# A change to a kernel

A Trainium2 kernel in Tile for eight cores. Each change is traced through the code before it is run; then its result is given, and at the end why.

## The reference

~~~python
import numpy as np
import jax
import jax.numpy as jnp
def _softmax(x, axis=-1):
    return jax.nn.softmax(x, axis=axis)
def _gelu(x):
    return jax.nn.gelu(x, approximate=True)
def _silu(x):
    return jax.nn.silu(x)
def _sigmoid(x):
    return jax.nn.sigmoid(x)
def _layernorm(x, axis=-1, eps=1e-05):
    m = jnp.mean(x, axis=axis, keepdims=True)
    v = jnp.var(x, axis=axis, keepdims=True)
    return (x - m) / jnp.sqrt(v + eps)
def _scatter_add(tgt, idx, src, axis=0):
    return tgt.at[idx].add(src)
def _segment_sum(src, seg, n):
    return jax.ops.segment_sum(src, seg, n)
kernel_name = 'mk_prb_d1_jaxref_r2_24aaca'
def setup_float32(seed: int=0):
    np.random.seed(seed)
    _w = jnp.asarray
    def _L0_attn_setup():
        import jax, jax.numpy as jnp
        import numpy as np
        EMB = 512
        HEADS = 16
        HEAD_DIM = EMB // HEADS
        key = jax.random.key(0)
        ks = jax.random.split(key, 5)
        B, N = (2, 1024)
        x = jax.random.normal(ks[0], (B, N, EMB), dtype=jnp.float32)
        lim_qkv = 1.0 / np.sqrt(EMB)
        qkv_w = jax.random.uniform(ks[1], (3 * EMB, EMB), minval=-lim_qkv, maxval=lim_qkv, dtype=jnp.float32)
        qkv_b = jax.random.uniform(ks[2], (3 * EMB,), minval=-lim_qkv, maxval=lim_qkv, dtype=jnp.float32)
        proj_w = jax.random.uniform(ks[3], (EMB, EMB), minval=-lim_qkv, maxval=lim_qkv, dtype=jnp.float32)
        proj_b = jax.random.uniform(ks[4], (EMB,), minval=-lim_qkv, maxval=lim_qkv, dtype=jnp.float32)
        return {'x': x, 'qkv_w': qkv_w, 'qkv_b': qkv_b, 'proj_w': proj_w, 'proj_b': proj_b}
    _L0_attn_in = _L0_attn_setup()
    def _L0_ffn_setup():
        import jax, jax.numpy as jnp
        import numpy as np
        TOP_K = 2
        key = jax.random.key(0)
        ks = jax.random.split(key, 6)
        B, S, D, E = (8, 2048, 512, 8)
        s = 1.0 / np.sqrt(D)
        return {'x': jax.random.normal(ks[0], (B, S, D), dtype=jnp.float32), 'Wr': jax.random.normal(ks[1], (D, E), dtype=jnp.float32) * s, 'br': jnp.zeros((E,), dtype=jnp.float32), 'W1': jax.random.normal(ks[2], (E, D, D), dtype=jnp.float32) * s, 'b1': jnp.zeros((E, D), dtype=jnp.float32), 'W2': jax.random.normal(ks[3], (E, D, D), dtype=jnp.float32) * s, 'b2': jnp.zeros((E, D), dtype=jnp.float32)}
    _L0_ffn_in = _L0_ffn_setup()
    _d = {'L0_attn_x': _L0_attn_in['x'], 'L0_attn_qkv_w': _L0_attn_in['qkv_w'], 'L0_attn_qkv_b': _L0_attn_in['qkv_b'], 'L0_attn_proj_w': _L0_attn_in['proj_w'], 'L0_attn_proj_b': _L0_attn_in['proj_b'], 'L0_ffn_Wr': _L0_ffn_in['Wr'], 'L0_ffn_br': _L0_ffn_in['br'], 'L0_ffn_W1': _L0_ffn_in['W1'], 'L0_ffn_b1': _L0_ffn_in['b1'], 'L0_ffn_W2': _L0_ffn_in['W2'], 'L0_ffn_b2': _L0_ffn_in['b2']}
    _x0 = _d['L0_attn_x']
    _d['L0_attn_x'] = jax.random.normal(jax.random.fold_in(jax.random.key(0), 1), (4, 2048, 512), dtype=_x0.dtype)
    del _x0
    return _d
def reference_float32(L0_attn_x, L0_attn_qkv_w, L0_attn_qkv_b, L0_attn_proj_w, L0_attn_proj_b, L0_ffn_Wr, L0_ffn_br, L0_ffn_W1, L0_ffn_b1, L0_ffn_W2, L0_ffn_b2):
    def _L0_attn_ref(x, qkv_w, qkv_b, proj_w, proj_b):
        import jax, jax.numpy as jnp
        import numpy as np
        EMB = 512
        HEADS = 16
        HEAD_DIM = EMB // HEADS
        B, N, C = x.shape
        scale = HEAD_DIM ** (-0.5)
        qkv = jnp.einsum('bnc,dc->bnd', x, qkv_w) + qkv_b
        qkv = qkv.reshape(B, N, 3, HEADS, HEAD_DIM).transpose(2, 0, 3, 1, 4)
        q, k, v = (qkv[0], qkv[1], qkv[2])
        attn = jnp.einsum('bhqd,bhkd->bhqk', q, k) * scale
        attn = jax.nn.softmax(attn, axis=-1)
        out = jnp.einsum('bhqk,bhkd->bhqd', attn, v)
        out = out.transpose(0, 2, 1, 3).reshape(B, N, C)
        return jnp.einsum('bnc,dc->bnd', out, proj_w) + proj_b
    def _L0_ffn_ref(x, Wr, br, W1, b1, W2, b2):
        import jax, jax.numpy as jnp
        import numpy as np
        TOP_K = 2
        k = TOP_K
        scores0 = x[:, 0, :] @ Wr + br
        _, idx = jax.lax.top_k(scores0, k)
        W1g, b1g = (W1[idx], b1[idx])
        W2g, b2g = (W2[idx], b2[idx])
        h = jnp.einsum('bsd,bkde->bkse', x, W1g) + b1g[:, :, None, :]
        h = jax.nn.gelu(h, approximate=False)
        o = jnp.einsum('bkse,bkef->bksf', h, W2g) + b2g[:, :, None, :]
        return jnp.sum(o, axis=1) / k
    x = L0_attn_x
    xn = _layernorm(x, axis=-1)
    x = x + _L0_attn_ref(xn, L0_attn_qkv_w, L0_attn_qkv_b, L0_attn_proj_w, L0_attn_proj_b) + _L0_ffn_ref(xn, L0_ffn_Wr, L0_ffn_br, L0_ffn_W1, L0_ffn_b1, L0_ffn_W2, L0_ffn_b2)
    return x
_drawn_inputs = setup_float32
def setup_float32(seed=0):
    import zlib
    import numpy as np
    out = dict(_drawn_inputs(seed))
    spreads = {'L0_ffn_br': (0.0, 0.1), 'L0_ffn_b1': (0.0, 0.1), 'L0_ffn_b2': (0.0, 0.1)}
    factors = {'L0_attn_qkv_w': 3.531, 'L0_attn_qkv_b': 4.175, 'L0_attn_proj_b': 3.037}
    for name, (base, spread) in spreads.items():
        noise = np.random.default_rng([zlib.crc32(name.encode()), seed]).standard_normal(out[name].shape)
        drawn = base * np.exp(spread * noise) if base else spread * noise
        out[name] = jnp.asarray(drawn.astype(out[name].dtype))
    for name, factor in factors.items():
        out[name] = (out[name] * factor).astype(out[name].dtype)
    return out
def setup_inputs():
    return {k: jnp.asarray(v).astype(jnp.bfloat16) for k, v in setup_float32(0).items()}
def reference(**inputs):
    out = reference_float32(**{k: v.astype(jnp.float32) for k, v in inputs.items()})
    return jax.tree.map(lambda v: v.astype(jnp.bfloat16), out)
~~~

## The kernel

This version passes the check below.

~~~python
import concourse.bass as bass
import concourse.tile as tile
from contextlib import ExitStack
from concourse import masks, mybir
from concourse.replica_groups import get_cc_xor_peer_info
F32 = mybir.dt.float32
BF16 = mybir.dt.bfloat16
I32 = mybir.dt.int32
U32 = mybir.dt.uint32
AF = mybir.ActivationFunctionType
ALU = mybir.AluOpType
AX = mybir.AxisListType
ACT = mybir.EngineType.Activation
PE = mybir.EngineType.PE
DVE = mybir.EngineType.DVE
SP = mybir.EngineType.SP
PSUM = bass.MemoryType.PSUM
D = 512
OWN = 1024
QC = 256
EPS = 1e-5
SCALE = 32 ** -0.5
GAMMA = 70.0
REC_MAX = 1e30
def input_shard_spec():
    return {"L0_attn_x": (("core_a", "core_b"), "hbm", None)}
def kernel(tc: tile.TileContext, ins: dict, outs: list) -> None:
    nc = tc.nc
    ins = {k: v[tuple(slice(None) for _ in v.shape)] for k, v in ins.items()}
    x = ins["L0_attn_x"]
    qkv_w, qkv_b = ins["L0_attn_qkv_w"], ins["L0_attn_qkv_b"]
    proj_w, proj_b = ins["L0_attn_proj_w"], ins["L0_attn_proj_b"]
    Wr, br = ins["L0_ffn_Wr"], ins["L0_ffn_br"]
    W1, b1 = ins["L0_ffn_W1"], ins["L0_ffn_b1"]
    W2, b2 = ins["L0_ffn_W2"], ins["L0_ffn_b2"]
    out = outs[0][:, :, :].flatten_outer_dims()
    with ExitStack() as st:
        st.enter_context(tc.manual_schedule(engines={PE, ACT, DVE, SP}))
        const = st.enter_context(tc.tile_pool(name="const", bufs=1))
        work = st.enter_context(tc.tile_pool(name="work", bufs=2))
        shp = st.enter_context(tc.tile_pool(name="shp", bufs=1))
        qp = st.enter_context(tc.tile_pool(name="qp", bufs=6))
        xt = [const.tile([128, 2, D], BF16, name=f"x{i}") for i in range(4)]
        def load_x(eng, i, t0=0, nt=2):
            src = x[0, i * 256 + t0 * 128:i * 256 + (t0 + nt) * 128, :]
            eng.dma_start(out=xt[i][:, t0:t0 + nt, :], in_=src.rearrange("(t p) d -> p t d", p=128))
        qw_v = qkv_w.rearrange("(b p) d -> p b d", p=128)
        wraw = shp.tile([128, 12, D], BF16, name="wraw", offset=0)
        praw = shp.tile([128, 4, D], BF16, name="praw", offset=12 * 1024)
        KW = 1026
        KT = [const.tile([128, 2, KW], BF16, name=f"KT{g}") for g in range(4)]
        load_x(nc.sync, 0, 0, 1)
        nc.scalar.dma_start(out=wraw[:, 4, :], in_=qw_v[:, 4, :])
        load_x(nc.sync, 0, 1, 1)
        nc.scalar.dma_start(out=wraw[:, 0, :], in_=qw_v[:, 0, :])
        tok = const.tile([128, 2, 4], BF16, name="tok")
        nc.sync.dma_start(out=tok[:, 0], in_=x[0, 0, :].rearrange("(p k) -> p k", k=4))
        for i in range(1, 4):
            load_x(nc.sync, i)
        qb = const.tile([128, 12], BF16, name="qb")
        nc.sync.dma_start(out=qb[:], in_=qkv_b.rearrange("(b p) -> p b", p=128))
        for b in (8, 9):
            nc.sync.dma_start(out=wraw[:, b, :], in_=qw_v[:, b, :])
        epst = const.tile([128, 1], F32, name="epst")
        nc.gpsimd.memset(epst[:], EPS)
        warm = const.tile([128, 1], F32, name="warm")
        nc.scalar.activation(warm[:], epst[:], AF.Sqrt)
        mhalf = const.tile([1, 1], F32, name="mhalf")
        nc.gpsimd.memset(mhalf[:], -0.5)
        ident = const.tile([128, 128], BF16, name="ident")
        masks.make_identity(nc, ident[:])
        wr = const.tile([128, 4, 8], BF16, name="wr")
        nc.sync.dma_start(out=wr[:], in_=Wr.rearrange("(p k) e -> p k e", k=4))
        brr = const.tile([1, 8], BF16, name="brr")
        nc.sync.dma_start(out=brr[:], in_=br.unsqueeze(0))
        half = nc.sync.snap(nc.sync.partition_id() % 2)
        for g in range(1, 4):
            for part in range(3):
                if part < 2 or g > 1:
                    nc.sync.dma_start(out=wraw[:, part * 4 + g, :], in_=qw_v[:, part * 4 + g, :])
        nc.sync.dma_start(out=praw[:], in_=proj_w.rearrange("(b p) d -> p b d", p=128))
        onesb = const.tile([128, 128], BF16, name="onesb")
        nc.gpsimd.memset(onesb[:], 1.0)
        halves = const.tile([128, 32], BF16, name="halves")
        nc.gpsimd.memset(halves[:], 0.5)
        selr = const.tile([128, 128], BF16, name="selr")
        nc.gpsimd.memset(selr[:], 0.0)
        blk = const.tile([128, 128], BF16, name="blk")
        nc.gpsimd.memset(blk[:], 0.0)
        for j in range(4):
            nc.gpsimd.memset(selr[32 * j:32 * j + 1, :], 1.0)
            nc.gpsimd.memset(blk[32 * j:32 * j + 32, 32 * j:32 * j + 32], 1.0)
        sel3 = const.tile([4, 128], BF16, name="sel3")
        nc.gpsimd.memset(sel3[:], 1.0)
        nc.gpsimd.memset(sel3[0:2, :], 2.0)
        qbf = const.tile([128, 8], F32, name="qbf")
        xnT = [const.tile([128, 4, 256], BF16, name=f"xnT{i}") for i in range(4)]
        xn, mvs, st6s, rss, nms = {}, {}, {}, {}, {}
        def ln_bn(i, t):
            if t == 0:
                st6s[i] = lnp.tile([128, 2, 6], F32, name="st6")
                mvs[i] = lnp.tile([128, 2, 2], F32, name="mv")
            nc.vector.bn_stats(st6s[i][:, t, :], xt[i][:, t, :])
        def ln_aggr(i):
            for t in range(2):
                nc.vector.bn_aggr(mvs[i][:, t, :], st6s[i][:, t, :])
        def ln_sqrt(i):
            rss[i] = lnp.tile([128, 2], F32, name="rs")
            nc.scalar.activation(rss[i][:], mvs[i][:, :, 1], AF.Sqrt, bias=epst[:])
        def ln_apply(i, engs):
            nms[i] = lnp.tile([128, 2], F32, name="nm")
            xn[i] = lnp.tile([128, 2, D], BF16, name="xn")
            nc.vector.reciprocal(rss[i][:], rss[i][:])
            nc.vector.scalar_tensor_tensor(nms[i][:], mvs[i][:, :, 0], -1.0, rss[i][:], op0=ALU.mult, op1=ALU.mult)
            for t, eng in enumerate(engs):
                eng.tensor_scalar(xn[i][:, t, :], xt[i][:, t, :], rss[i][:, t:t + 1], nms[i][:, t:t + 1], op0=ALU.mult, op1=ALU.add)
        def transpose_pair(ps, i):
            for t in (1, 0):
                for k in range(4):
                    nc.tensor.transpose(ps[:, k, t * 128:t * 128 + 128], xn[i][:, t, k * 128:k * 128 + 128], ident[:])
            yield
            if i == 3:
                nc.vector.tensor_copy(xnT[i][:], ps)
            else:
                nc.scalar.copy(xnT[i][:], ps)
        wT = const.tile([128, 12, 4, 128], BF16, name="wT")
        pT = const.tile([128, 4, D], BF16, name="pT")
        def w_transpose(ps, blks, cp):
            ps = ps.rearrange("p (j k c) -> p j k c", j=2, k=4)
            for j, b in enumerate(blks):
                for k in range(4):
                    nc.tensor.transpose(ps[:, j, k, :], wraw[:, b, k * 128:k * 128 + 128], ident[:])
            yield
            for j, b in enumerate(blks):
                cp(wT[:, b], ps[:, j])
        def p_transpose(ps, k0):
            ps = ps.rearrange("p (k c) -> p k c", k=2)
            for k in range(2):
                for b in range(4):
                    nc.tensor.transpose(ps[:, k, b * 128:b * 128 + 128], praw[:, b, (k0 + k) * 128:(k0 + k) * 128 + 128], ident[:])
            yield
            nc.vector.tensor_copy(pT[:, k0:k0 + 2, :], ps)
        QT, CR, sqq = {}, {}, {}
        V = [const.tile([128, 2, 2, 4, 2, 128], BF16, name=f"V{g}") for g in range(2)]
        kmx = [const.tile([128, 8], F32, name=f"kmx{g}") for g in range(4)]
        k2 = [const.tile([128, 1], F32, name=f"k2_{g}") for g in range(4)]
        sqk = {}
        def q_proj(ps, c, g):
            for k in range(4):
                nc.tensor.matmul(ps, wT[:, g, k, :], xnT[c][:, k, :], start=k == 0, stop=k == 3)
            yield
            QT[c, g] = qp.tile([128, QC], BF16, name="QT")
            nc.vector.tensor_scalar(QT[c, g][:], ps, qbf[:, g:g + 1], None, op0=ALU.add)
            sqq[c, g] = work.tile([128, QC], BF16, name="sqq", bufs=3)
            nc.vector.tensor_tensor(sqq[c, g][:], QT[c, g][:], QT[c, g][:], op=ALU.mult)
        def q_shift(ps, c, g):
            nc.tensor.matmul(ps, blk[:], sqq[c, g][:], start=True, stop=True)
            yield
            b = work.tile([128, QC], F32, name="qn")
            nc.vector.tensor_scalar(b[:], ps, k2[g][:], None, op0=ALU.mult)
            nc.vector.tensor_scalar(b[:].bitcast(I32), b[:].bitcast(I32), 1, None, op0=ALU.logical_shift_right)
            nc.vector.tensor_scalar(b[:].bitcast(I32), b[:].bitcast(I32), float(0x1FC00100), None, op0=ALU.add)
            CR[c, g] = qp.tile([128, QC], BF16, name="CR")
            nc.vector.tensor_scalar(CR[c, g][:], b[:], -1.01 / SCALE, GAMMA / SCALE, op0=ALU.mult, op1=ALU.add)
        def k_proj(ps, g, i, on_act=False):
            for k in range(4):
                nc.tensor.matmul(ps, wT[:, 4 + g, k, :], xnT[i][:, k, :], start=k == 0, stop=k == 3)
            yield
            dst = KT[g][:, i // 4, (i % 4) * 256:(i % 4) * 256 + 256]
            if on_act:
                nc.scalar.activation(dst, ps, AF.Identity, bias=qbf[:, 4 + g:5 + g])
            else:
                nc.vector.tensor_scalar(dst, ps, qbf[:, 4 + g:5 + g], None, op0=ALU.add)
            if not on_act:
                k_sq(g, i, nc.vector)
        def k_sq(g, i, eng):
            dst = KT[g][:, i // 4, (i % 4) * 256:(i % 4) * 256 + 256]
            sqk[g, i] = work.tile([128, 256], BF16, name="sqk", bufs=4)
            eng.tensor_tensor(sqk[g, i][:], dst, dst, op=ALU.mult)
        def k_norm(ps, g, i):
            nc.tensor.matmul(ps, blk[:], sqk[g, i][:], start=True, stop=True)
            yield
            nc.vector.tensor_reduce(kmx[g][:, i:i + 1], ps, op=ALU.max, axis=AX.X)
            if i == 3:
                nc.vector.tensor_reduce(kf(g, 0), kmx[g][:, 0:4], op=ALU.max, axis=AX.X)
        def kf(g, h):
            return KT[g][:, h, 1024:1026].bitcast(F32)
        rounds = []
        def swap(dst, src):
            with tc.collective(replica_groups=[list(range(8))], shared_outs=[dst], sems=1, alternate_barrier_sems=True) as cc:
                (recv,) = cc.sems
                for arm in tc.SwitchCoreId([mybir.EngineType.Pool], n=128):
                    p = get_cc_xor_peer_info(arm.logical, 1, node_id_4=arm.node_id_4)
                    cc.remote_dma(dst, src, remote_sem=recv, pid=p.peer_pid, routing_id=p.peer_routing_id,
                                  dma_engine_mask=p.peer_dma_mask)
                cc.wait_inc(recv, 16, acquire=[dst])
        def k_share(g):
            swap(KT[g][:, 1, :], KT[g][:, 0, :])
        def v_share(g):
            f = lambda h: V[g // 2][:, h, g % 2].rearrange("p a b c -> p (a b c)")
            swap(f(1), f(0))
        def k_max(g):
            nc.vector.tensor_tensor(k2[g][:], kf(g, 0), kf(g, 1), op=ALU.max)
            nc.vector.tensor_scalar(k2[g][:], k2[g][:], SCALE * SCALE, None, op0=ALU.mult)
        def v_proj(ps, gp, i, on_act=False):
            ps = ps.rearrange("p (t c) -> p t c", t=2)
            w = wT[:, 8 + 2 * gp:10 + 2 * gp].rearrange("p g k c -> p k g c")
            for t in range(2):
                for k in range(4):
                    nc.tensor.matmul(ps[:, t, :].rearrange("p (g c) -> p g c", g=2), xnT[i][:, k, t * 128:t * 128 + 128], w[:, k],
                                     start=k == 0, stop=k == 3)
            yield
            (nc.scalar.copy if on_act else nc.vector.tensor_copy)(V[gp][:, 0, :, i].rearrange("p g t c -> p t g c"), ps.rearrange("p t (g c) -> p t g c", g=2))
        def v_bias(ps):
            for k in range(4):
                nc.tensor.matmul(ps[0:1, :], qb[:, 8 + k:9 + k], pT[:, k, :], start=k == 0, stop=k == 3)
            yield
            nc.vector.tensor_copy(bvr[:], ps[0:1, :])
            nc.sync.dma_start(out=brow[1:2, :], in_=bvr[:])
        def load_token():
            src = tok[:, bass.ds(half, 1), :].rearrange("p o k -> p (o k)")
            nc.sync.dma_start(out=x0d[:], in_=src)
            nc.sync.dma_start(out=x0c[:], in_=src)
            nc.sync.dma_start(out=x0r[:], in_=x0d[:].rearrange("p k -> (p k)").unsqueeze(0))
        x0d = st.enter_context(tc.tile_pool(name="dram", bufs=1, space=bass.MemoryType.DRAM)).tile([128, 4], BF16, name="x0d")
        x0r = const.tile([1, D], BF16, name="x0r")
        x0c = const.tile([128, 4], BF16, name="x0c")
        def routing(ps):
            for k in range(4):
                nc.tensor.matmul(ps[0:1, 0:8], x0c[:, k:k + 1], wr[:, k, :], start=k == 0, stop=k == 3)
            for k in range(4):
                nc.tensor.matmul(ps[0:1, 8:16], onesb[:, 0:1], wr[:, k, :], start=k == 0, stop=k == 3)
            yield
            st6 = const.tile([1, 6], F32, name="r_st")
            mv = const.tile([1, 2], F32, name="r_mv")
            rs = const.tile([1, 1], F32, name="r_rs")
            nc.vector.bn_stats(st6[:], x0r[:])
            nc.vector.bn_aggr(mv[:], st6[:])
            nc.vector.tensor_scalar(mv[:, 1:2], mv[:, 1:2], EPS, None, op0=ALU.add)
            nc.gpsimd.tensor_tensor(rs[:], mv[:, 1:2], mhalf[:], op=ALU.pow)
            d = const.tile([1, 16], F32, name="r_d")
            nc.vector.tensor_copy(d[:], ps[0:1, 0:16])
            t1 = const.tile([1, 8], F32, name="r_t1")
            nc.vector.tensor_scalar(t1[:], d[:, 8:16], mv[:, 0:1], None, op0=ALU.mult)
            nc.vector.tensor_tensor(t1[:], d[:, 0:8], t1[:], op=ALU.subtract)
            nc.vector.tensor_scalar(t1[:], t1[:], rs[:], None, op0=ALU.mult)
            sc = const.tile([1, 8], F32, name="r_sc")
            nc.vector.tensor_tensor(sc[:], t1[:], brr[:], op=ALU.add)
            mx = const.tile([1, 8], F32, name="r_mx")
            ix = const.tile([1, 8], U32, name="r_ix")
            nc.vector.max(mx[:], sc[:])
            nc.vector.max_index(ix[:], mx[:], sc[:])
            load_experts(ix)
        w1t = [const.tile([128, 4, D], BF16, name=f"w1_{e}") for e in range(2)]
        w2t = [const.tile([128, 4, D], BF16, name=f"w2_{e}") for e in range(2)]
        b1t = [const.tile([128, 4], BF16, name=f"b1_{e}") for e in range(2)]
        b1f = [const.tile([128, 4], F32, name=f"b1f_{e}") for e in range(2)]
        brow = const.tile([4, D], BF16, name="brow")
        bvr = const.tile([1, D], BF16, name="bvr")
        def load_experts(ix):
            nc.sync.dma_start(out=brow[0:1, :], in_=proj_b.unsqueeze(0))
            rr = [nc.sync.value_load(ix[0:1, e:e + 1], min_val=0, max_val=7) for e in range(2)]
            for e in range(2):
                nc.sync.dma_start(out=w1t[e][:], in_=W1[bass.ds(rr[e], 1), :, :].rearrange("o (k p) f -> p (o k) f", p=128))
                nc.sync.dma_start(out=b1t[e][:], in_=b1[bass.ds(rr[e], 1), :].rearrange("o (k p) -> p (o k)", p=128))
            for e in range(2):
                nc.sync.dma_start(out=w2t[e][:], in_=W2[bass.ds(rr[e], 1), :, :].rearrange("o (k p) f -> p (o k) f", p=128))
                nc.sync.dma_start(out=brow[2 + e:3 + e, :], in_=b2[bass.ds(rr[e], 1), :])
        HT = [const.tile([128, 2, 2, 4, 128], BF16, name=f"HT{c}") for c in range(4)]
        def ffn1(ps, e, h2, c):
            ps = ps.rearrange("p (h t q) -> p h t q", h=2, t=2)
            if h2 == 0 and c == 0:
                nc.vector.tensor_copy(b1f[e][:], b1t[e][:])
            for h in range(2):
                hb = 2 * h2 + h
                for k in range(4):
                    nc.tensor.matmul(ps[:, h].rearrange("p t q -> p (t q)"), w1t[e][:, k, hb * 128:hb * 128 + 128], xnT[c][:, k, :],
                                     start=k == 0, stop=k == 3)
            yield
            nc.vector.tensor_tensor(HT[c][:, :, e, 2 * h2:2 * h2 + 2, :].rearrange("p t h q -> p h t q"), ps,
                                    b1f[e][:, 2 * h2:2 * h2 + 2].unsqueeze(2).unsqueeze(3).broadcast_to([128, 2, 2, 128]), op=ALU.add)
        def gelu(c):
            sl = HT[c][:].rearrange("p a b c d -> p (a b c d)")
            nc.scalar.activation(sl, sl, AF.Gelu)
        def res(c, t):
            return HT[c][:, t].rearrange("p a b c -> p (a b c)").bitcast(F32)
        def ffn2(ps, c, t, part):
            if part == 0:
                nc.tensor.matmul(ps, sel3[:], brow[:], start=True, stop=False)
            for k in range(4):
                nc.tensor.matmul(ps, HT[c][:, t, part, k, :], w2t[part][:, k, :], start=False, stop=part == 1 and k == 3)
            yield
            if part == 1:
                nc.vector.scalar_tensor_tensor(res(c, t), ps, 0.5, xt[c][:, t, :], op0=ALU.mult, op1=ALU.add)
        OT = [const.tile([128, 4, QC], BF16, name=f"OT{c}") for c in range(4)]
        T2 = const.tile([128, QC], F32, name="T2")
        nc.gpsimd.memset(T2[:], 0.0)
        fl = const.tile([128, 3], F32, name="fl")
        Pt, PA, S = {}, {}, {}
        def qk(n, c, g, i):
            S[n] = [psS.tile([128, 2, 512], F32, name="S") for _ in range(2)]
            for j in range(4):
                sl = slice(32 * j, 32 * j + 32)
                nc.tensor.matmul(S[n][j // 2][:, j % 2, :].rearrange("p (b q) -> p b q", b=2), selr[sl, :],
                                 CR[c, g][sl, :].unsqueeze(1).broadcast_to([32, 2, QC]),
                                 start=True, stop=False, skip_group_check=True)
            for kb in range(2):
                for j in range(4):
                    sl = slice(32 * j, 32 * j + 32)
                    o = (i % 4) * 256 + kb * 128
                    nc.tensor.matmul(S[n][j // 2][:, j % 2, kb * 256:kb * 256 + 256], KT[g][sl, i // 4, o:o + 128],
                                     QT[c, g][sl, :], start=False, stop=True, skip_group_check=True)
        def qk_half(n, c, g, i, t):
            S[n] = [psS.tile([128, 2, 512], F32, name="S") for _ in range(2)]
            q = slice(t * 128, t * 128 + 128)
            for j in range(4):
                sl = slice(32 * j, 32 * j + 32)
                nc.tensor.matmul(S[n][j // 2][:, j % 2, :].rearrange("p (b q) -> p b q", b=4), selr[sl, :],
                                 CR[c, g][sl, q].unsqueeze(1).broadcast_to([32, 4, 128]),
                                 start=True, stop=False, skip_group_check=True)
            for b in range(4):
                for j in range(4):
                    sl = slice(32 * j, 32 * j + 32)
                    o = (i % 2) * 512 + b * 128
                    nc.tensor.matmul(S[n][j // 2][:, j % 2, b * 128:b * 128 + 128], KT[g][sl, i // 2, o:o + 128],
                                     QT[c, g][sl, q], start=False, stop=True, skip_group_check=True)
        def av_half(n, g, i, acc):
            for b in range(4):
                for j in range(4):
                    nc.tensor.matmul(acc[32 * j:32 * j + 32, 0:128], V[g // 2][:, i // 2, g % 2, (i % 2) * 2 + b // 2, b % 2, 32 * j:32 * j + 32],
                                     Pt[n][:, j, b // 2, (b % 2) * 128:(b % 2) * 128 + 128],
                                     start=i == 0 and b == 0, stop=i == 3 and b == 3, skip_group_check=True)
        def sums_half(n, i, acc):
            for b in range(2):
                for j in range(4):
                    nc.tensor.matmul(acc[32 * j:32 * j + 32, 256:384], halves[:], PA[n][:, j, b * 128:b * 128 + 128],
                                     start=False, stop=i == 3 and b == 1, skip_group_check=True)
        def attn_end_half(c, g, acc, t):
            asb = work.tile([128, 2, QC], F32, name="asb")
            rec = work.tile([128, QC], F32, name="rec")
            nc.vector.tensor_scalar(asb[:, 1, 0:128], acc[:, 256:384], 1e-36, None, op0=ALU.max)
            nc.vector.tensor_copy(asb[:, 0, 0:128], acc[:, 0:128])
            nc.vector.reciprocal(rec[:, 0:128], asb[:, 1, 0:128])
            nc.vector.tensor_tensor(OT[c][:, g, t * 128:t * 128 + 128], asb[:, 0, 0:128], rec[:, 0:128], op=ALU.mult)
            nc.vector.tensor_reduce(fl[:, 1 + t:2 + t], rec[:, 0:128], op=ALU.max, axis=AX.X)
        def expo(n):
            Pt[n] = pp.tile([128, 4, 2, QC], BF16, name="P")
            for h in range(2):
                nc.scalar.activation(Pt[n][:, 2 * h:2 * h + 2].rearrange("p j b q -> p j (b q)"), S[n][h][:], AF.Exp, scale=SCALE)
        def padd(n):
            PA[n] = pap.tile([128, 4, QC], BF16, name="PA")
            nc.vector.tensor_tensor(PA[n][:], Pt[n][:, :, 0, :], Pt[n][:, :, 1, :], op=ALU.add)
        def av(n, g, i, acc):
            for kb in range(2):
                for j in range(4):
                    nc.tensor.matmul(acc[32 * j:32 * j + 32, 0:256], V[g // 2][:, i // 4, g % 2, i % 4, kb, 32 * j:32 * j + 32],
                                     Pt[n][:, j, kb, :], start=i == 0 and kb == 0, stop=i == 7 and kb == 1, skip_group_check=True)
        def sums(n, i, acc):
            for j in range(4):
                nc.tensor.matmul(acc[32 * j:32 * j + 32, 256:512], halves[:], PA[n][:, j, :],
                                 start=False, stop=i == 7, skip_group_check=True)
        def attn_end(c, g, acc, check=True):
            asb = work.tile([128, 2, QC], F32, name="asb")
            rec = work.tile([128, QC], F32, name="rec")
            nc.vector.tensor_scalar(asb[:, 1, :], acc[:, 256:512], 1e-36, None, op0=ALU.max)
            nc.vector.tensor_copy(asb[:, 0, :], acc[:, 0:256])
            for h in range(2):
                sl = slice(h * 128, h * 128 + 128)
                nc.vector.reciprocal(rec[:, sl], asb[:, 1, sl])
                nc.gpsimd.tensor_tensor(OT[c][:, g, sl], asb[:, 0, sl], rec[:, sl], op=ALU.mult)
            if check:
                nc.gpsimd.tensor_tensor(T2[:], T2[:], rec[:], op=ALU.add)
        mine = {}
        def proj(ps, c, t):
            if t == 0:
                mine[c] = work.tile([128, 2 * D + 2], BF16, name="mine")
            for k in range(4):
                nc.tensor.matmul(ps, OT[c][:, k, t * 128:t * 128 + 128], pT[:, k, :], start=k == 0, stop=k == 3)
            yield
            nc.vector.scalar_tensor_tensor(mine[c][:, t * D:t * D + D], ps, 0.5, res(c, t), op0=ALU.mult, op1=ALU.add)
        def emit_out(c, t0=0, nt=2, flags=False):
            n, w = nt * D + (2 if flags else 0), nt * D
            rounds.append(c)
            ev = shp.tile([128, 8, n], BF16, name=f"ev{c}_{t0}", offset=(16 + 17 * (len(rounds) % 2)) * 1024)
            with tc.collective(replica_groups=[list(range(8))], shared_outs=[ev[:]], sems=1, alternate_barrier_sems=True) as cc:
                (recv,) = cc.sems
                inc = cc.remote_dma_broadcast_einops(ev[:], mine[c][:, t0 * D:t0 * D + n], remote_sem=recv, repeat="R p f -> S p R f")
                cc.wait_inc(recv, inc, acquire=[ev[:]])
            for r in range(8):
                o = r * OWN + c * 256 + t0 * 128
                dst = out[o:o + nt * 128, :].rearrange("(t p) d -> p t d", p=128)
                nc.sync.dma_start(out=dst, in_=ev[:, r, 0:w].rearrange("p (t d) -> p t d", t=nt))
            return ev
        with tc.tile_pool(name="ps0", bufs=1, space=PSUM) as ps0, tc.tile_pool(name="lnp", bufs=2) as lnp:
            def run(*gens):
                for gen in gens:
                    next(gen)
                for gen in gens:
                    next(gen, None)
            def tl(name, shape=(128, 256), dt=F32, bufs=1):
                return ps0.tile(list(shape), dt, name=name, bufs=bufs)[:]
            def w_own(blks):
                run(w_transpose(tl("w", [128, 1024], BF16, 2), blks, nc.scalar.copy))
            def x_own(i):
                run(transpose_pair(tl("x", [128, 4, 256], BF16, 2), i))
            def k_own(i, eng):
                run(k_proj(tl("K", bufs=2), 0, i, on_act=True))
                k_sq(0, i, eng)
            def n_own(i):
                run(k_norm(tl("N", bufs=2), 0, i))
            def v_own(i):
                run(v_proj(tl("w", [128, 1024], BF16, 2).bitcast(F32), 0, i, on_act=True))
            ve, po = nc.vector, nc.gpsimd
            def spin(n):
                ps = tl("N", bufs=2)
                for _ in range(n):
                    nc.tensor.matmul(ps[:, 0:128], ident[:], ident[:], start=True, stop=True)
            w_own([4])
            ln_bn(0, 0)
            ln_bn(0, 1)
            ln_aggr(0)
            ln_sqrt(0)
            w_own([0])
            ln_apply(0, (ve, ve))
            swap(tok[:, 1], tok[:, 0])
            load_token()
            ln_bn(1, 0)
            ln_bn(1, 1)
            ln_aggr(1)
            x_own(0)
            ln_sqrt(1)
            ln_bn(2, 0)
            ln_apply(1, (po, ve))
            nc.vector.tensor_copy(qbf[:], qb[:, 0:8])
            k_own(0, po)
            ln_bn(2, 1)
            ln_aggr(2)
            ln_sqrt(2)
            w89 = w_transpose(tl("w", [128, 1024], BF16, 2), [8, 9], nc.scalar.copy)
            next(w89)
            x_own(1)
            ln_bn(3, 0)
            ln_apply(2, (po, ve))
            next(w89, None)
            k_own(1, po)
            ln_bn(3, 1)
            ln_aggr(3)
            ln_sqrt(3)
            x_own(2)
            ln_apply(3, (po, ve))
            spin(8)
            k_own(2, po)
            n_own(0)
            n_own(1)
            x_own(3)
            run(q_proj(tl("N", bufs=2), 0, 0))
            k_own(3, ve)
            n_own(2)
            n_own(3)
            nc.scalar.activation(warm[:], epst[:], AF.Exp)
            k_share(0)
            qs = q_shift(tl("N", bufs=2), 0, 0)
            next(qs)
            for i in range(4):
                v_own(i)
            k_max(0)
            next(qs, None)
            v_share(0)
        pp = st.enter_context(tc.tile_pool(name="pp", bufs=4, reuse_waits="tile"))
        pap = st.enter_context(tc.tile_pool(name="pap", bufs=4, reuse_waits="tile"))
        psS = st.enter_context(tc.tile_pool(name="psS", bufs=3, space=PSUM, reuse_waits="tile"))
        psB = st.enter_context(tc.tile_pool(name="psB", bufs=1, space=PSUM, reuse_waits="tile"))
        bank = [psB.tile([128, 512], F32, name=f"bk{i}") for i in range(2)]
        work_q = []
        def add(due, cost, half, fn, *a):
            work_q.append((due, cost, half, fn, a))
        def h_w(bk, blks):
            return w_transpose(bk.bitcast(BF16), blks, nc.vector.tensor_copy)
        def h_p(bk, k0):
            return p_transpose(bk.bitcast(BF16), k0)
        units = [(g, c) for g in range(2) for c in range(4)] + [(2, 0), (2, 1), (2, 2), (3, 0), (3, 1), (3, 2), (2, 3), (3, 3)]
        pos = {u: i for i, u in enumerate(units)}
        first_of = [pos[g, 0] for g in range(4)]
        f1 = [(e, h2, c) for e in range(2) for h2 in range(2) for c in range(4)]
        def add_q(c, g):
            add(pos[g, c] - 0.6, 530, True, q_proj, c, g)
            add(pos[g, c] - 0.4, 130, True, q_shift, c, g)
        add(0, 0, False, routing)
        add(1, 0, None, v_share, 1)
        for g in range(3):
            add_q(1, g)
            nx = first_of[g + 1]
            ks = nx - 2
            add(ks, 530, False, h_w, (4 + g + 1, g + 1))
            fill = [(1050, False, ffn1) + t for t in f1[:(5, 6, 5)[g]]]
            f1 = f1[(5, 6, 5)[g]:]
            if g == 1:
                fill += [(530, False, h_p, 0), (530, False, h_p, 2), (1050, False, v_bias)]
            if g == 0:
                fill[0:0] = [(260, False, h_w, (10, 11))] + [(1050, False, v_proj, 1, i) for i in range(4)]
            if g == 2:
                pass
            for i in range(4):
                add(ks, 530, True, k_proj, g + 1, i)
            add_q(2, g)
            for i in range(4):
                add(ks, 130, True, k_norm, g + 1, i)
            add(ks, 0, None, k_share, g + 1)
            add_q(3, g)
            for j, w in enumerate(fill):
                add(4 * g + 4 if g < 2 else 10, *w)
                if g == 0 and j == 4:
                    add(4, 0, None, v_share, 2)
                    add(6, 0, None, v_share, 3)
            add(nx - 0.6, 0, None, k_max, g + 1)
            add_q(0, g + 1)
        for c in range(1, 4):
            add_q(c, 3)
        N = 128
        order = [(c, g, i) for g, c in units for i in range(8)]
        H = N - 8
        acc_of = lambda n: bank[(n // 8) % 2] if n < H + 4 else bank[0]
        def qk_step(n):
            if n < H:
                qk(n, *order[n])
            else:
                qk_half(n, 3, 3, n % 4, (n - H) // 4)
        qk_step(0)
        credit, CT = 0, 1500
        work_q.sort(key=lambda w: w[0])
        issued, pend = {}, []
        def ready(n, w, force):
            due, cost, half, fn, a = w
            if pend:
                return fn is ffn2 and a == pend[0]
            if fn is routing:
                return force or n > 1
            if fn is ffn2:
                return a[2] == 0 and (force or n % 8 != 1)
            if fn is k_norm:
                return (k_proj, a) in issued and (force or issued[k_proj, a] < n)
            if fn is q_shift:
                return (q_proj, a) in issued and (a[1] == 0 or (k_max, (a[1],)) in issued) and (force or issued[q_proj, a] < n)
            if fn is q_proj:
                return sum(f is q_proj and (q_shift, b) not in issued for f, b in issued) < 2
            if fn is k_share:
                return all((k_norm, (a[0], i)) in issued for i in range(4))
            if fn is v_share:
                return a[0] < 2 or all((v_proj, (1, i)) in issued for i in range(4))
            if fn is emit_out:
                return all((proj, (a[0], t)) in issued for t in range(2))
            if fn is k_max:
                return (k_share, a) in issued and (force or issued[k_share, a] < n - 4)
            return True
        def run_items(n, force=False, small=False):
            bk = bank[(n // 8 + (n % 8 > 1)) % 2] if n < H + 6 else bank[1]
            gens, h, total, now = [], 0, 0, []
            while h < 2:
                w = next((w for w in work_q if ready(n, w, force) and not (small and w[1] > 200)), None)
                if w is None:
                    break
                due, cost, half, fn, a = w
                if h and (half is not True or total + cost > 1100):
                    break
                work_q.remove(w)
                if half is None:
                    fn(*a)
                    issued[fn, a] = n
                    continue
                if fn is ffn2:
                    pend[:] = [(a[0], a[1], 1)] if a[2] == 0 else []
                gen = fn(bk[:, h * 256:h * 256 + 256] if half else bk[:], *a)
                next(gen)
                gens.append(gen)
                now.append((fn, a))
                total += cost
                h += 1 if half else 2
            for gen in gens:
                next(gen, None)
            for f in now:
                issued[f] = n
            return total
        for n in range(N + 1):
            u, i = n // 8, n % 8
            if n == 80:
                for c in range(4):
                    gelu(c)
                for c in range(4):
                    for t in range(2):
                        for part in range(2):
                            add(pos[3, c] + 0.5, 1050 + 260 * (part == 0), False, ffn2, c, t, part)
                work_q.sort(key=lambda w: w[0])
            if n < N:
                expo(n)
            if 1 <= n <= N:
                padd(n - 1)
            if n % 2 == 0 and n >= 2:
                for m in (n - 2, n - 1):
                    if m < H:
                        av(m, order[m][1], order[m][2], acc_of(m))
                    elif m < N:
                        av_half(m, 3, m % 4, acc_of(m))
                for m in (n - 3, n - 2) if n < N else (n - 3, n - 2, n - 1):
                    if not 0 <= m < N:
                        continue
                    if m >= H:
                        sums_half(m, m % 4, acc_of(m))
                        if m % 4 == 3:
                            if m == N - 1:
                                nc.vector.tensor_reduce(fl[:, 0:1], T2[:], op=ALU.max, axis=AX.X)
                            attn_end_half(3, 3, acc_of(m), (m - H) // 4)
                            if m < N - 1:
                                work_q[0:0] = [(0, 1050, False, proj, (3, 0))]
                        continue
                    sums(m, order[m][2], acc_of(m))
                    if order[m][2] == 7:
                        c, g, _ = order[m]
                        attn_end(c, g, acc_of(m))
                        if g == 3:
                            work_q[0:0] = [(0, 1050, False, proj, (c, 0)), (0, 1050, False, proj, (c, 1)), (0, 0, None, emit_out, (c,))]
            if n < N:
                left, pace = 0, 0
                for w in work_q:
                    left += w[1]
                    if w[0] > u:
                        pace = max(pace, left / max(1, (w[0] - u) * 8 - i))
                credit = min(credit + pace, 3500)
                if n == 80:
                    for _ in range(6):
                        credit -= run_items(n)
                elif work_q and i != 2:
                    if i % 2:
                        credit -= run_items(n)
                    else:
                        credit -= run_items(n, small=credit < CT)
                if i == 7:
                    while work_q and work_q[0][0] <= u + 1:
                        print("forced", u, work_q[0][3].__name__)
                        credit -= run_items(n, True)
            if n + 1 < N:
                qk_step(n + 1)
        while work_q:
            run_items(N - 1, True)
        emit_out(3, 0, 1)
        for _ in proj(bank[1][:], 3, 1):
            pass
        nc.vector.tensor_reduce(mine[3][:, 2 * D:2 * D + 2].bitcast(F32), fl[:], op=ALU.max, axis=AX.X)
        ev = emit_out(3, 1, 1, flags=True)
        fm = const.tile([128, 1], F32, name="fm")
        nc.vector.tensor_reduce(fm[:], ev[:, :, D:D + 2].bitcast(F32).rearrange("p r o -> p (r o)"), op=ALU.max, axis=AX.X)
        fb = const.tile([128, 1], BF16, name="fb")
        nc.vector.tensor_scalar(fb[:], fm[:], REC_MAX, None, op0=ALU.is_gt)
        fc = const.tile([1, 1], I32, name="fc")
        nc.tensor.matmul(bank[0][0:1, 0:1], fb[:], onesb[:, 0:1], start=True, stop=True)
        nc.vector.tensor_scalar(fc[:], bank[0][0:1, 0:1], 1.0, None, op0=ALU.min)
        unsafe = nc.values_load(fc[0:1, 0:1], min_val=0, max_val=1)
        with tc.If(unsafe > 0):
            for c in range(4):
                for g in range(4):
                    for _ in q_proj(bank[0][:, 0:256], c, g):
                        pass
                    mq = work.tile([128, 2, 4, 2], F32, name="mq")
                    for t in range(2):
                        for j in range(4):
                            sl = slice(32 * j, 32 * j + 32)
                            for h in range(2):
                                sp = psS.tile([128, 2, 512], F32, name="S")
                                for a in range(2):
                                    nc.tensor.matmul(sp[:, a, :], QT[c, g][sl, t * 128:t * 128 + 128],
                                                     KT[g][sl, h, a * 512:a * 512 + 512], start=True, stop=True)
                                nc.vector.tensor_reduce(mq[:, t, j, h:h + 1], sp[:].rearrange("p a n -> p (a n)"), op=ALU.max, axis=AX.X)
                    ct = work.tile([128, 2, 4, 32], BF16, name="ct")
                    nc.vector.memset(ct[:], 0.0)
                    nc.vector.tensor_tensor(mq[:, :, :, 0], mq[:, :, :, 0], mq[:, :, :, 1], op=ALU.max)
                    nc.vector.tensor_scalar(ct[:, :, :, 0], mq[:, :, :, 0], -1.0, None, op0=ALU.mult)
                    CR[c, g] = qp.tile([128, QC], BF16, name="CR")
                    tp = bank[1][:].bitcast(BF16)
                    for t in range(2):
                        nc.tensor.transpose(tp[:, t * 128:t * 128 + 128], ct[:, t].rearrange("p h z -> p (h z)"), ident[:])
                    nc.vector.tensor_copy(CR[c, g][:], tp[:, 0:256])
                    for i in range(8):
                        n = N + (c * 4 + g) * 8 + i
                        qk(n, c, g, i)
                        expo(n)
                        padd(n)
                        av(n, g, i, bank[0])
                        sums(n, i, bank[0])
                    attn_end(c, g, bank[0], check=False)
                for t in range(2):
                    for _ in proj(bank[t][:], c, t):
                        pass
                emit_out(c)
~~~

## The check

Each version is built for the chip and then run in the instruction-level simulator with its race detector on. The run must end, and the outputs must be finite and agree with the reference within bounds. A version can fail by a data race, a semaphore race, a deadlock, NaN or inf, wrong values, a read of memory that it has not written, or a refusal by the build. The simulator fills memory that was never written with NaN and refuses most reads of bytes that still belong to an earlier tile. Tile gives a tile its slot at its first write; tiles of one tag take their slots in the order in which the code first writes them, while other ready work may be reordered; a deadlock over slots is found when the kernel is built.

## Change 1, to the kernel above

~~~diff
--- before.py
+++ after.py
@@ -140,7 +140,7 @@
                     nc.tensor.transpose(ps[:, k, b * 128:b * 128 + 128], praw[:, b, (k0 + k) * 128:(k0 + k) * 128 + 128], ident[:])
             yield
             nc.vector.tensor_copy(pT[:, k0:k0 + 2, :], ps)
-        QT, CR, sqq = {}, {}, {}
+        QT, CR, QN, sqq = {}, {}, {}, {}
         V = [const.tile([128, 2, 2, 4, 2, 128], BF16, name=f"V{g}") for g in range(2)]
         kmx = [const.tile([128, 8], F32, name=f"kmx{g}") for g in range(4)]
         k2 = [const.tile([128, 1], F32, name=f"k2_{g}") for g in range(4)]
@@ -156,12 +156,16 @@
         def q_shift(ps, c, g):
             nc.tensor.matmul(ps, blk[:], sqq[c, g][:], start=True, stop=True)
             yield
-            b = work.tile([128, QC], F32, name="qn")
-            nc.vector.tensor_scalar(b[:], ps, k2[g][:], None, op0=ALU.mult)
-            nc.vector.tensor_scalar(b[:].bitcast(I32), b[:].bitcast(I32), 1, None, op0=ALU.logical_shift_right)
+            b = QN[c, g] = work.tile([128, QC], F32, name="qn", bufs=3)
+            root(b, ps)
+            nc.vector.tensor_scalar(b[:], b[:], -1.01, None, op0=ALU.mult)
+            if (c, g) == (0, 0):
+                yield
+            CR[c, g] = qp.tile([128, QC], BF16, name="CR")
+            nc.vector.tensor_scalar(CR[c, g][:], b[:], k2[g][:], GAMMA / SCALE, op0=ALU.mult, op1=ALU.add)
+        def root(b, src):
+            nc.vector.tensor_scalar(b[:].bitcast(I32), src.bitcast(I32), 1, None, op0=ALU.logical_shift_right)
             nc.vector.tensor_scalar(b[:].bitcast(I32), b[:].bitcast(I32), float(0x1FC00100), None, op0=ALU.add)
-            CR[c, g] = qp.tile([128, QC], BF16, name="CR")
-            nc.vector.tensor_scalar(CR[c, g][:], b[:], -1.01 / SCALE, GAMMA / SCALE, op0=ALU.mult, op1=ALU.add)
         def k_proj(ps, g, i, on_act=False):
             for k in range(4):
                 nc.tensor.matmul(ps, wT[:, 4 + g, k, :], xnT[i][:, k, :], start=k == 0, stop=k == 3)
@@ -184,7 +188,7 @@
             if i == 3:
                 nc.vector.tensor_reduce(kf(g, 0), kmx[g][:, 0:4], op=ALU.max, axis=AX.X)
         def kf(g, h):
-            return KT[g][:, h, 1024:1026].bitcast(F32)
+            return KT[g][:, h, 1024:1025]
         rounds = []
         def swap(dst, src):
             with tc.collective(replica_groups=[list(range(8))], shared_outs=[dst], sems=1, alternate_barrier_sems=True) as cc:
@@ -195,13 +199,13 @@
                                   dma_engine_mask=p.peer_dma_mask)
                 cc.wait_inc(recv, 16, acquire=[dst])
         def k_share(g):
-            swap(KT[g][:, 1, :], KT[g][:, 0, :])
+            swap(KT[g][:, 1, 0:1025], KT[g][:, 0, 0:1025])
         def v_share(g):
             f = lambda h: V[g // 2][:, h, g % 2].rearrange("p a b c -> p (a b c)")
             swap(f(1), f(0))
         def k_max(g):
             nc.vector.tensor_tensor(k2[g][:], kf(g, 0), kf(g, 1), op=ALU.max)
-            nc.vector.tensor_scalar(k2[g][:], k2[g][:], SCALE * SCALE, None, op0=ALU.mult)
+            root(k2[g], k2[g][:])
         def v_proj(ps, gp, i, on_act=False):
             ps = ps.rearrange("p (t c) -> p t c", t=2)
             w = wT[:, 8 + 2 * gp:10 + 2 * gp].rearrange("p g k c -> p k g c")
@@ -373,13 +377,13 @@
         mine = {}
         def proj(ps, c, t):
             if t == 0:
-                mine[c] = work.tile([128, 2 * D + 2], BF16, name="mine")
+                mine[c] = work.tile([128, 2 * D + 1], BF16, name="mine")
             for k in range(4):
                 nc.tensor.matmul(ps, OT[c][:, k, t * 128:t * 128 + 128], pT[:, k, :], start=k == 0, stop=k == 3)
             yield
             nc.vector.scalar_tensor_tensor(mine[c][:, t * D:t * D + D], ps, 0.5, res(c, t), op0=ALU.mult, op1=ALU.add)
         def emit_out(c, t0=0, nt=2, flags=False):
-            n, w = nt * D + (2 if flags else 0), nt * D
+            n, w = nt * D + (1 if flags else 0), nt * D
             rounds.append(c)
             ev = shp.tile([128, 8, n], BF16, name=f"ev{c}_{t0}", offset=(16 + 17 * (len(rounds) % 2)) * 1024)
             with tc.collective(replica_groups=[list(range(8))], shared_outs=[ev[:]], sems=1, alternate_barrier_sems=True) as cc:
@@ -448,21 +452,23 @@
             ln_sqrt(3)
             x_own(2)
             ln_apply(3, (po, ve))
-            spin(8)
+            v_own(0)
+            x_own(3)
             k_own(2, po)
+            k_own(3, ve)
             n_own(0)
             n_own(1)
-            x_own(3)
-            run(q_proj(tl("N", bufs=2), 0, 0))
-            k_own(3, ve)
             n_own(2)
             n_own(3)
+            k_share(0)
+            run(q_proj(tl("N", bufs=2), 0, 0))
             nc.scalar.activation(warm[:], epst[:], AF.Exp)
-            k_share(0)
+            v_own(1)
             qs = q_shift(tl("N", bufs=2), 0, 0)
             next(qs)
-            for i in range(4):
-                v_own(i)
+            v_own(2)
+            next(qs)
+            v_own(3)
             k_max(0)
             next(qs, None)
             v_share(0)
@@ -644,10 +650,10 @@
         emit_out(3, 0, 1)
         for _ in proj(bank[1][:], 3, 1):
             pass
-        nc.vector.tensor_reduce(mine[3][:, 2 * D:2 * D + 2].bitcast(F32), fl[:], op=ALU.max, axis=AX.X)
+        nc.vector.tensor_reduce(mine[3][:, 2 * D:2 * D + 1], fl[:], op=ALU.max, axis=AX.X)
         ev = emit_out(3, 1, 1, flags=True)
         fm = const.tile([128, 1], F32, name="fm")
-        nc.vector.tensor_reduce(fm[:], ev[:, :, D:D + 2].bitcast(F32).rearrange("p r o -> p (r o)"), op=ALU.max, axis=AX.X)
+        nc.vector.tensor_reduce(fm[:], ev[:, :, D:D + 1].rearrange("p r o -> p (r o)"), op=ALU.max, axis=AX.X)
         fb = const.tile([128, 1], BF16, name="fb")
         nc.vector.tensor_scalar(fb[:], fm[:], REC_MAX, None, op0=ALU.is_gt)
         fc = const.tile([1, 1], I32, name="fc")
~~~

### Trace

1. Diff, hunk by hunk.
 - A dict `QN` is added.
 - `q_shift`: tag `qn` gets bufs=3. `root(b, ps)` reads PSUM as I32, then b is multiplied by -1.01. (0,0) gets a second `yield`. CR now uses `k2[g]` as a pointer scalar.
 - `kf` becomes one BF16 column, 1024.
 - `k_share` swaps columns 0:1025.
 - `k_max` takes a root in place of the SCALE² factor.
 - `mine` has 1025 columns, and `n` with flags is 513.
 - Prologue: `spin` is dropped, `v_own(0)`, `x_own(3)`, `k_own(3)` and `k_share(0)` move earlier, and `qs` is stepped three times.
 - Tail: flags are reduced into one BF16 column and read back as BF16.

2. The formula. Before: b = sqrt(|q|²·k2·SCALE²), and CR = -1.01/SCALE·b + GAMMA/SCALE, which is -1.01|q||k| + GAMMA/SCALE. After: b = -1.01·sqrt(|q|²), and CR = b·sqrt(k2) + GAMMA/SCALE. These are algebraically equal, and the SCALE factor dropped from `k_max` matches the one dropped from CR.

3. Does a second approximate root move the shift too far? Halving the bits and adding 0x1FC00100 gives (1+m/2)-style values at or above the true root, by up to about 6 percent, so the product is up to about 12 percent high. BF16 rounding of the maximum of |k|² can lower it by at most 2^-8 relative, so its root by about 0.2 percent, inside the 1.01. For size: q variance is about 3.531²/3 = 4.2 per element, |q| about 11.5, and with max |k| near 17, SCALE|q||k| is about 35. Twelve percent of that costs about 4 in an exponent offset by 70. Row sums stay far above 1e-36, and exponents stay below about 70, so BF16 P is finite. No wrong value here.

4. Is `root` legal on its operands? `src.bitcast(I32)` on ps is an F32 PSUM slice of 256 columns. The Trainium skill's PSUM page allows VectorE to read any dtype at an element-aligned address, and the output is SBUF. Logical shifts work on raw bits. The add is the passing constant, and 0x1FC00100 spans 21 significant bits, so it is exact in fp32. For `k2`, shift and add run in place on [128,1], same address and width. The CR instruction mixes a pointer scalar with an immediate, as `routing` and LN need no conversion for F32. Closed.

5. Who steps the generator? `(c, g) == (0, 0)` occurs only in the prologue: `add_q(1..3,0)` and `add_q(0,g+1)` never enqueue it. First `next(qs)`: matmul. Second: roots and -1.01. Third, after `k_max(0)`: CR. Thus k2[0] is written before its read. Elsewhere `next(gen)` and `next(gen, None)` finish q_shift, with `k_max` required by `ready`.

6. Column 1024. `k_norm` at i=3 reduces kmx 0:4 into `KT[g][:,0,1024]`. `k_share` sends 0:1025, 2050 bytes, to half 1, and acquires it. `k_max` reads both. Column 1025 is neither written nor read, and attention reads stop at 1023. Tile width stays 1026, so half 1 starts at byte 2052, element-aligned. No unwritten read.

7. Prologue order. `v_own(0)` reads wT 8,9, copied at `next(w89, None)` earlier, and xnT[0]. `x_own(3)` reads xn[3] from `ln_apply(3, (po, ve))`, already written above. `k_own(2)` and `k_own(3)` follow their xnT. Could sqk slots lock? `sqk` 0..3 are all live before `n_own(0)`, and bufs=4 gives exactly four; no fifth is written until later `k_proj`, after n_own releases. Tag K has two banks: k_own(2) and (3) take the slots that (0) and (1) freed. Tag N: n_own 0..3, q_proj and q_shift alternate over two. When q_shift's tile waits on `root`, no later N tile is requested. Tag w: v_own(0) onward drains through ACT copies in order. No cycle.

8. `k_share(0)` precedes `q_proj(0,0)`. It needs `n_own(3)`, issued just before, and all four KT slices. Collective order remains tok, K0, V0, so alternate semaphores meet the same sequence on each core. `v_share(0)` still follows all four `v_own`. `spin` carried no wait beyond its own N slot; wT and ident are unaffected.

9. SBUF space, since qn grows by 1024 bytes.
 - const, unpadded, sums to about 112554.
 - work: sqq 1536, qn 3072, sqk 2048, asb 4096, rec 2048, mine 4100, mq 128, ct 1024, together 18052.
 - qp 6144, pp 16384, pap 8192.
 - shp: 33·1024 + 16384 = 50176.
 - Total 211502. Padding to 32 bytes adds about 690, giving about 212190.
 
 The SBUF page gives about 208 KiB usable, about 212,800. It fits with about 600 bytes. `lnp` closes before pp and pap open, and is smaller than them.

10. PSUM: ps0 has four tags of two banks, all eight; later psS 6 plus psB 2. Unchanged.

11. The flags. `mine[3][:, 1024:1025]` is the last column of 1025. `emit_out(3,1,1,flags=True)` sends 512:1025, 513 columns, and ev is [128,8,513]. `ev[:, :, 512:513]` is therefore covered by the received data. Row pitch 1026 bytes is legal for BF16; no F32 bitcast remains that would need 4-byte alignment. A flag near 1e30 keeps its range in BF16, and real reciprocals are far below. `emit_out(3,0,1)` reads only columns 0:512, disjoint from the later writes.

12. Could the builder refuse a BF16 output of `tensor_reduce`? Both new ones (`kf` and the mine flag) use `op=ALU.max`, which selects an element and accumulates no rounding. The Trainium skill does not say where the builder draws that line, so some doubt remains; likewise for a 2050-byte remote row, though element alignment holds.

13. Weighing: no race, unwritten read or slot cycle emerged. The riskiest new accesses are the BF16 max reductions, closed numerically by `op=ALU.max`, and the sum with about 600 bytes spare. The prediction is that the version passes.

Verdict before the run: it passes the check (chance of passing: 77 in 100).

### Result

The version passed the check.

## Why change 1 passed

A near version produced NaN or inf:

~~~text
concourse.bass_interp.WorkerFailure: Worker process crashed during simulation: 3 (exit code 1)
Worker 3 raised bass_rust.NonfiniteError: mine_6673 has 32 nan elements, 0.048638132295719845%
~~~

From that version to this one:

~~~diff
--- before.py
+++ after.py
@@ -189,5 +189,5 @@
                 nc.vector.tensor_reduce(kf(g, 0), kmx[g][:, 0:4], op=ALU.max, axis=AX.X)
         def kf(g, h):
-            return KT[g][:, h, 1024:1026].bitcast(F32)
+            return KT[g][:, h, 1024:1025]
         rounds = []
         def swap(dst, src):
@@ -200,5 +200,5 @@
                 cc.wait_inc(recv, 16, acquire=[dst])
         def k_share(g):
-            swap(KT[g][:, 1, :], KT[g][:, 0, :])
+            swap(KT[g][:, 1, 0:1025], KT[g][:, 0, 0:1025])
         def v_share(g):
             f = lambda h: V[g // 2][:, h, g % 2].rearrange("p a b c -> p (a b c)")
@@ -378,5 +378,5 @@
         def proj(ps, c, t):
             if t == 0:
-                mine[c] = work.tile([128, 2 * D + 2], BF16, name="mine")
+                mine[c] = work.tile([128, 2 * D + 1], BF16, name="mine")
             for k in range(4):
                 nc.tensor.matmul(ps, OT[c][:, k, t * 128:t * 128 + 128], pT[:, k, :], start=k == 0, stop=k == 3)
@@ -384,5 +384,5 @@
             nc.vector.scalar_tensor_tensor(mine[c][:, t * D:t * D + D], ps, 0.5, res(c, t), op0=ALU.mult, op1=ALU.add)
         def emit_out(c, t0=0, nt=2, flags=False):
-            n, w = nt * D + (2 if flags else 0), nt * D
+            n, w = nt * D + (1 if flags else 0), nt * D
             rounds.append(c)
             ev = shp.tile([128, 8, n], BF16, name=f"ev{c}_{t0}", offset=(16 + 17 * (len(rounds) % 2)) * 1024)
@@ -651,8 +651,8 @@
         for _ in proj(bank[1][:], 3, 1):
             pass
-        nc.vector.tensor_reduce(mine[3][:, 2 * D:2 * D + 2].bitcast(F32), fl[:], op=ALU.max, axis=AX.X)
+        nc.vector.tensor_reduce(mine[3][:, 2 * D:2 * D + 1], fl[:], op=ALU.max, axis=AX.X)
         ev = emit_out(3, 1, 1, flags=True)
         fm = const.tile([128, 1], F32, name="fm")
-        nc.vector.tensor_reduce(fm[:], ev[:, :, D:D + 2].bitcast(F32).rearrange("p r o -> p (r o)"), op=ALU.max, axis=AX.X)
+        nc.vector.tensor_reduce(fm[:], ev[:, :, D:D + 1].rearrange("p r o -> p (r o)"), op=ALU.max, axis=AX.X)
         fb = const.tile([128, 1], BF16, name="fb")
         nc.vector.tensor_scalar(fb[:], fm[:], REC_MAX, None, op0=ALU.is_gt)
~~~

The risky place is the flag column that `emit_out(3, 1, 1, flags=True)` broadcasts. Here `tensor_reduce(mine[3][:, 2 * D:2 * D + 1], fl[:], ...)` writes a real BF16 maximum, so every source element is a value.

The near version stored an F32 there through `mine[3][:, 2 * D:2 * D + 2].bitcast(F32)` and sent the two halves as BF16. The low half is mantissa bits; where bits 14 to 7 are all ones and bits 6 to 0 are not all zero, it reads as a BF16 NaN.

The message fits: 32/0.00048638 = 65792 = 128·514, the source slice 512:1026. `sums` multiplies by `halves[:]`, so the 32 partitions of one block hold the same reciprocals, and so the same flag; one unlucky value gives exactly 32 NaNs. The check judged the sent elements as BF16, the dtype of the slice sent: that comes from the message. A copy would carry the bits intact, so harm on a chip is unlikely (not run).

The kernel before change 1 has the same bitcast. Nothing there prevents the pattern; its shift rounds differently, so its low halves were likely ordinary numbers.

The trace in hindsight. The forecast was right. Steps 6 and 11 decided it by tracing the one-column flags, but saw only coverage, range and alignment there, not that F32 halves sent as BF16 can read as NaN.

Step 9: "sums to about 112554" should be 112582. The total is then 211530, and padding of 662 gives 212192, so about 600 bytes spare still holds.

Step 11: "no F32 bitcast remains" fails as written, since `res` still ends in `.bitcast(F32)`; it holds for the flags.

Step 5: "with `k_max` required by `ready`" is too broad. `ready` waives it where `a[1] == 0`; for those items the prologue's `k_max(0)` has already run, so the conclusion stands.

The pass settles step 12's doubt about a BF16 output of a max `tensor_reduce` and the 2050-byte row for the build and simulator; on a chip, not run.

To carry over. When a flag shares a BF16 tile that a collective sends, check that it is stored as a BF16 value: an F32 bitcast over two columns can show the checker a NaN in its low half, depending on the data.
